# Graph network with two attention layers and three relational convolution layers

A Trainium2 kernel in raw Bass, and a series of changes to it. Each change is traced through the code, then its result is given.

`count_edges` has VectorE write one-hot tiles `hot_src` and `hot_key` into `acc`, and TensorE multiplies them into the count banks `cnt_ps`; `s_hot` and `s_free` pace the two engines tile by tile. In the same block ScalarE writes `h`, TensorE multiplies `hT` with `wu`, GPSIMD adds `x` and `bu` to `x2`, and SP stores counts and `x2` to DRAM. `norm_and_project` normalises each of the ten node tiles, projects it, and has VectorE form products in `prod` and reduce them to attention scores. `gat_attention`, `project2`, `update_x` and `rgcn` follow, each stage mostly with its own semaphores. Every engine has its own instruction stream, so inside a block only explicit semaphore waits order accesses by different engines to shared buffers.

## The inputs

The reference program's inputs, by name, type and shape:

~~~text
x: float32 [1250, 768]
src: int32 [21250]
dst: int32 [21250]
edge_type_3: int32 [21250]
node_type_3: int32 [1250]
L0_gnn_norm_g: float32 [768]
L0_gnn_norm_b: float32 [768]
L0_gnn_W1: float32 [768, 768]
L0_gnn_a_src1: float32 [4, 192]
L0_gnn_a_dst1: float32 [4, 192]
L0_gnn_b1: float32 [768]
L0_gnn_W2: float32 [768, 192]
L0_gnn_a_src2: float32 [2, 96]
L0_gnn_a_dst2: float32 [2, 96]
L0_gnn_b2: float32 [192]
L0_gnn_Wu: float32 [960, 768]
L0_gnn_bu: float32 [768]
L1_gnn_node_emb: float32 [3, 128]
L1_gnn_w_rel1: float32 [3, 896, 896]
L1_gnn_w_root1: float32 [896, 896]
L1_gnn_b1: float32 [896]
L1_gnn_w_rel2: float32 [3, 896, 768]
L1_gnn_w_root2: float32 [896, 768]
L1_gnn_b2: float32 [768]
L1_gnn_w_rel3: float32 [3, 768, 768]
L1_gnn_w_root3: float32 [768, 768]
L1_gnn_b3: float32 [768]
~~~

## The kernel

This version passes the check below. Parts that the changes do not touch are left out, as marked.

~~~python
from contextlib import ExitStack
import concourse.bass as bass
from concourse import mybir
ALU = mybir.AluOpType
ACT = mybir.ActivationFunctionType
AX = mybir.AxisListType
F32 = mybir.dt.float32
F32R = mybir.dt.float32r
BF16 = mybir.dt.bfloat16
I16 = mybir.dt.int16
I32 = mybir.dt.int32
P = 128
EPS = 1e-5
SLOPE = 0.2
NEG = -1e30
TYPE_STEP = 4096
GROUP = 32
def ds(start, size):
    return bass.ds(start, size)
def gnn_kernel(nc, A, out):
    N, D = A["x"].shape
    E = A["src"].shape[0]
    R, D1 = A["w_all1"].shape[0] - 1, A["w_all1"].shape[1]
    TD = A["L1_gnn_node_emb"].shape[1]
    H1, C1 = A["L0_gnn_a_src1"].shape
    H2, C2 = A["L0_gnn_a_src2"].shape
    T = -(-N // P)
    NP = T * P
    LAST = N - (T - 1) * P
    DK = D // P
    ET = -(-E // P)
    EA, EB = P * P, ET - P
    EFULL = E // P - P
    NG = NP // GROUP
    GC = R * GROUP
    QG = P // GROUP
    SB = 512 // GC
    assert SB * 2 >= T and D % P == 0 and T % 2 == 0 and EFULL >= 0
    root = ExitStack()
    def sb(ctx, name, shape, dt):
        return ctx.enter_context(nc.sbuf_tensor(name, shape, dt))
    def pb(ctx, name, shape, dt=F32):
        return ctx.enter_context(nc.psum_tensor(name, shape, dt))
    def sem(ctx, name):
        return ctx.enter_context(nc.semaphore(name))
    counts_dram = nc.dram_tensor("counts_scratch", [R, T, P, T * P], F32, kind="Internal").ap()
    x2_dram = nc.dram_tensor("x2_scratch", [NP, D], F32, kind="Internal").ap()
    arow_dram = [nc.dram_tensor(f"arow_scratch{i}", [H * T, P], F32, kind="Internal").ap()
                 for i, H in enumerate((H1, H2))]
    uvrow_dram = [nc.dram_tensor(f"uvrow_scratch{i}", [2 * H * T, P], F32, kind="Internal").ap()
                  for i, H in enumerate((H1, H2))]
    with root:
# ... lines 53 to 61 left out
        with gat:
            C0 = sb(gat, "C0", [P, T, NP], F32)
            sc1 = sb(gat, "scores1", [P, 2, H1, T], F32)
            with ExitStack() as first:
# ... lines 66 to 71 left out
                bu = sb(first, "bu", [P, D], F32)
                s_xpad, s_x, s_w, s_gb = (sem(first, n) for n in ("x_padded", "x_in", "w_in", "gb_in"))
                with ExitStack() as ctx:
                    count_edges(nc, A, ctx, sb, pb, sem, ident, inv_g, C0, acc, counts_dram, x2_dram, locals())
                with ExitStack() as ctx:
                    norm_and_project(nc, A, ctx, sb, pb, sem, ident, inv_g, inv, h1e, sc1, locals())
            neg = sb(gat, "neg", [P, T, NP], BF16)
            out1 = sb(gat, "out1", [P, T, D], F32)
            with ExitStack() as ctx:
# ... lines 81 to 83 left out
            wu_a = sb(gat, "wu_a", [P, D], F32)
            wu_b = sb(gat, "wu_b", [H2 * C2 - P, D], F32)
            with ExitStack() as ctx:
                project2(nc, A, ctx, sb, pb, sem, ident, out1, h2e, locals())
            out2 = out1[:, :, 0:H2 * C2]
            with ExitStack() as ctx:
                gat_attention(nc, A, ctx, sb, pb, sem, ident, C0, neg, h2e, out2, H2, C2, "2",
                              arow_dram[1], uvrow_dram[1], None, locals())
            with ExitStack() as ctx:
                update_x(nc, A, ctx, sb, pb, sem, ident, out2, x2_dram, locals())
        with ExitStack() as ctx:
            rgcn(nc, A, ctx, sb, pb, sem, ident, inv, x2_dram, counts_dram, out, locals())
def count_edges(nc, A, ctx, sb, pb, sem, ident, inv_g, C0, acc, counts_dram, x2_dram, dims):
    T, NP, ET, EA, EB, EFULL = (dims[k] for k in ("T", "NP", "ET", "EA", "EB", "EFULL"))
    NG, GC, QG, SB, R, E = (dims[k] for k in ("NG", "GC", "QG", "SB", "R", "E"))
    STEP = 6
    VISITS = -(-ET // STEP)
    COUNT_BITS = VISITS.bit_length()
    RANGE_BITS = ET.bit_length() + COUNT_BITS
    INVERSE = (1 << 16) // STEP + 1
    assert all(x * INVERSE >> 16 == x // STEP for x in range(ET + STEP))
    PAIR = 2 * QG
    raw = acc[:, 0, 0:6 * P].bitcast(I32).rearrange("p (a h e) -> p a h e", a=3, h=2)
    hot_src = acc[:, 5:T].rearrange("p t d -> p (t d)")[:, 0:STEP * NP // 2].bitcast(BF16).rearrange(
        "p (a n) -> p a n", a=STEP)
    hot_key = acc[:, 1, 0:STEP * GC // 2].bitcast(BF16).rearrange("p (a n) -> p a n", a=STEP)
    D, DK = dims["D"], dims["DK"]
    HALF = D // 2
    h, hT, x2 = (acc[:, i, 0:D] for i in (2, 3, 4))
    x, wu, bu, eps, x_mv, x_st = (dims[k] for k in ("x", "wu", "bu", "eps", "x_mv", "x2_st"))
    s_xpad, s_x, s_w, s_gb = (dims[k] for k in ("s_xpad", "s_x", "s_w", "s_gb"))
    edges = sb(ctx, "edges_f", [P, 3, 2, P], F32)
    key = edges[:, 2]
    src_col = sb(ctx, "src_col", [P, 2 * P], F32)
    key_col = sb(ctx, "key_col", [P, 2 * P], F32)
    iota_src = sb(ctx, "iota_src", [P, NP], I16)
    iota_key = sb(ctx, "iota_key", [P, NG * GC], I16)
    ones = sb(ctx, "count_ones", [P, P], F32)
    ones_b = sb(ctx, "count_ones_b", [P, 1], BF16)
    span = sb(ctx, "tile_span", [P, 2, 2], F32)
    span_b = sb(ctx, "tile_span_b", [P, 2, 2, NG], F32)
    jcol = sb(ctx, "jcol", [NG, ET], F32)
    gcol = sb(ctx, "gcol", [NG, 2], F32)
    tri = sb(ctx, "tri", [NG, NG], F32)
    hit = edges[0:NG, 0:2].rearrange("g a h p -> g (a h p)")[:, 0:3 * ET].rearrange("g (m j) -> g m j", m=3)
    rng = sb(ctx, "rng", [NG, 6], F32)
    rng_i = sb(ctx, "rng_i", [NG, 2], I32)
    spans_i = sb(ctx, "spans_i", [1, 2 * NG], I32)
    shifted = sb(ctx, "shifted", [1, NG], I32)
    table = sb(ctx, "table", [1, NG], I32)
    stage = [sb(ctx, f"count_stage{i}", [P, R, T, P], F32R) for i in range(2)]
    zero_b = sb(ctx, "zero_b", [P, 512], BF16)
    cnt_ps = [[pb(ctx, f"cnt_ps{i}{b}", [P, 512]) for b in range(2)] for i in range(2)]
    misc = pb(ctx, "misc_ps", [P, 512])
# ... lines 138 to 150 left out
    def ranges(eng):
        def read(g):
            word = eng.value_load(table[0:1, ds(g, 1)], min_val=0, max_val=(NG * VISITS << RANGE_BITS) - 1)
            return (word % (1 << RANGE_BITS) // (1 << COUNT_BITS), word % (1 << COUNT_BITS),
                    word // (1 << RANGE_BITS))
        return read
    with nc.Block() as block:
        @block.sync
        def _(sp):
# ... lines 160 to 173 left out
            sp.dma_start(x[0:LAST, T - 1, :], A["x"][(T - 1) * P:]).then_inc(s_x, 16)
            sp.dma_start(wu[:], A["L0_gnn_Wu"][0:D].rearrange("(k p) n -> p k n", p=P)).then_inc(s_w, 16)
            sp.dma_start(bu[:], A["L0_gnn_bu"].rearrange("(a d) -> a d", a=1).to_broadcast([P, D])).then_inc(s_w, 16)
            with nc.allow_non_contiguous_dma(reason="two vectors of one column per feature tile"):
                sp.dma_start(gb[:, 0, :], A["L0_gnn_norm_g"].rearrange("(k p) -> p k", p=P)).then_inc(s_gb, 16)
                sp.dma_start(gb[:, 1, :], A["L0_gnn_norm_b"].rearrange("(k p) -> p k", p=P)).then_inc(s_gb, 16)
            sp.dma_start(w1[:], A["L0_gnn_W1"].rearrange("(k p) n -> p k n", p=P)).then_inc(s_gb, 16)
            for half in range(2):
                sp.sem_inc(s_out[half], 16 * R)
            with sp.Fori(0, T // 2) as t2:
                for half in range(2):
                    sp.wait_ge(s_copied, PAIR * t2 + QG * (half + 1) + 2)
                    for r in range(R):
                        sp.dma_start(counts_dram[r, ds(2 * t2 + half, 1)].rearrange("o p n -> (o p) n"),
                                     stage[half][:, r].rearrange("p t d -> p (t d)").bitcast(F32)).then_inc(s_out[half], 16)
                    sp.wait_ge(s_x2, 2 * t2 + half + 1)
                    sp.dma_start(x2_dram[ds((2 * t2 + half) * P, P), :], x2).then_inc(s_kept, 16)
            for half in range(2):
                sp.wait_ge(s_out[half], 16 * R * (T // 2 + 1))
            sp.wait_ge(s_kept, 16 * (T + 1))
        @block.gpsimd
        def _(pool):
            pool.memset(dims["x"][:, T - 1, :], 0.0).then_inc(dims["s_xpad"], 1)
            pool.memset(ones[:], 1.0).then_inc(s_const, 1)
            pool.memset(eps[:], EPS).then_inc(s_const, 1)
            pool.memset(zero_b[:], 0.0).then_inc(s_const, 1)
            pool.iota(iota_src[:], [[1, NP]], base=0, channel_multiplier=0,
                      allow_small_or_imprecise_dtypes=True).then_inc(s_const, 1)
            pool.iota(iota_key[:].rearrange("p (g r i) -> p g r i", g=NG, r=R),
                      [[GROUP, NG], [TYPE_STEP, R], [1, GROUP]], base=0, channel_multiplier=0,
                      allow_small_or_imprecise_dtypes=True).then_inc(s_const, 1)
            pool.iota(jcol[:], [[1, ET]], base=0, channel_multiplier=0,
                      allow_small_or_imprecise_dtypes=True).then_inc(s_const, 1)
            pool.iota(gcol[:], [[GROUP - 1, 2]], base=0, channel_multiplier=GROUP,
                      allow_small_or_imprecise_dtypes=True).then_inc(s_const, 1)
            pool.wait_ge(s_const, 2)
            pool.affine_select(out=ident[:], in_=ones[:], compare_op=ALU.is_equal, fill=0.0, base=0,
                               pattern=[[-1, P]], channel_multiplier=1).then_inc(s_const, 1)
            pool.affine_select(out=tri[:], in_=ones[0:NG, 0:NG], compare_op=ALU.is_ge, fill=0.0, base=-1,
                               pattern=[[1, NG]], channel_multiplier=-1).then_inc(s_const, 1)
            pool.sem_inc(s_c0, 2)
            with pool.Fori(0, T // 2) as t2:
                for half in range(2):
                    t = 2 * t2 + half
                    pool.wait_ge(s_copied, PAIR * t2 + QG * (half + 1) + 2)
                    cols = C0[:, :, ds(t * P, P)]
                    st = stage[half]
                    pool.tensor_tensor(cols, st[:, 0].bitcast(F32), st[:, 1].bitcast(F32), ALU.add)
                    pool.drain()
                    pool.tensor_tensor(cols, cols, st[:, 2].bitcast(F32), ALU.add)
                    pool.drain()
                    diag = C0[:, ds(t, 1), ds(t * P, P)].rearrange("p o d -> p (o d)")
                    pool.tensor_tensor(diag, diag, ident[:], ALU.add).then_inc(s_c0, 1)
                    pool.wait_ge(s_yc, t + 2)
                    pool.tensor_tensor(x2, x2, x[:, ds(t, 1), :].rearrange("p o d -> p (o d)"), ALU.add)
                    pool.drain()
                    pool.tensor_tensor(x2, x2, bu[:], ALU.add).then_inc(s_x2, 1)
        N_CONST = 9
        @block.vector
        def _(dve):
            nc.vector.memset(raw[:, 0, 1, :], -1)
            nc.vector.memset(raw[:, 1, 1, :], NP - 1)
            nc.vector.memset(raw[:, 2, 1, :], R).then_inc(s_pad, 1)
            dve.wait_ge(s_load, 16 * 3 * (1 + (EFULL > 0) + (EB > EFULL)))
            step = 0
            nc.vector.tensor_copy(edges[:], raw[:]).then_inc(s_dve, 1)
            step += 1
            dve.wait_ge(s_dve, step)
            nc.vector.scalar_tensor_tensor(key, edges[:, 2], float(TYPE_STEP), edges[:, 1],
                                           ALU.mult, ALU.add).then_inc(s_edge_f, 1)
            nc.vector.tensor_reduce(span[:, :, 0:1], edges[:, 1], AX.X, ALU.min)
            nc.vector.tensor_reduce(span[:, :, 1:2], edges[:, 1], AX.X, ALU.max).then_inc(s_dve, 1)
            step += 1
# ... lines 247 to 257 left out
            dve.wait_ge(s_bc, 1)
            nc.vector.tensor_scalar(hit[:, 0], deg[0:NG, 0:ET], gcol[:, 1:2], None, ALU.is_le).then_inc(s_dve, 1)
            step += 1
            dve.wait_ge(s_dve, step)
# ... lines 262 to 264 left out
            dve.wait_ge(s_dve, step)
            nc.vector.scalar_tensor_tensor(hit[:, 0], jcol[:], 1.0, hit[:, 1], ALU.add, ALU.mult)
            nc.vector.tensor_scalar(hit[:, 2], jcol[:], -1.0, float(2 * P), ALU.mult, ALU.add).then_inc(s_dve, 1)
            step += 1
            dve.wait_ge(s_dve, step)
            nc.vector.tensor_tensor(hit[:, 2], hit[:, 2], hit[:, 1], ALU.mult).then_inc(s_dve, 1)
            step += 1
            dve.wait_ge(s_dve, step)
            nc.vector.tensor_reduce(rng[:, 3:4], hit[:, 0], AX.X, ALU.max)
            nc.vector.tensor_reduce(rng[:, 4:5], hit[:, 2], AX.X, ALU.max).then_inc(s_dve, 1)
            step += 1
            dve.wait_ge(s_dve, step)
            nc.vector.tensor_scalar(rng[:, 1:2], rng[:, 3:4], 1.0, None, ALU.max)
            nc.vector.tensor_scalar(rng[:, 5:6], rng[:, 4:5], -1.0, float(2 * P), ALU.mult, ALU.add).then_inc(s_dve, 1)
            step += 1
            dve.wait_ge(s_dve, step)
            nc.vector.scalar_tensor_tensor(rng[:, 0:1], rng[:, 1:2], -1.0, rng[:, 5:6],
                                           ALU.add, ALU.min).then_inc(s_dve, 1)
            step += 1
            dve.wait_ge(s_dve, step)
            nc.vector.tensor_tensor(rng[:, 3:4], rng[:, 1:2], rng[:, 0:1], ALU.subtract).then_inc(s_dve, 1)
            step += 1
            dve.wait_ge(s_dve, step)
            nc.vector.tensor_scalar(rng_i[:, 0:1], rng[:, 3:4], float(STEP - 1), float(INVERSE), ALU.add,
                                    ALU.mult).then_inc(s_dve, 1)
            step += 1
            dve.wait_ge(s_dve, step)
            nc.vector.tensor_scalar(rng_i[:, 1:2], rng_i[:, 0:1], 16, None, ALU.logical_shift_right).then_inc(s_dve, 1)
            step += 1
            dve.wait_ge(s_dve, step)
            nc.vector.tensor_copy(rng[:, 3:4], rng_i[:, 1:2]).then_inc(s_dve, 1)
            step += 1
            dve.wait_ge(s_dve, step)
            nc.vector.scalar_tensor_tensor(rng[:, 2:3], rng[:, 0:1], float(1 << COUNT_BITS), rng[:, 3:4], ALU.mult,
                                           ALU.add).then_inc(s_row, 1)
            dve.wait_ge(s_pre, 1)
            nc.vector.tensor_copy(spans_i[:], misc[0:1, 0:2 * NG]).then_inc(s_dve, 1)
            step += 1
            dve.wait_ge(s_dve, step)
# ... lines 304 to 323 left out
            with dve.Fori(0, NG) as g:
                first, visits, before = read(g)
                with dve.Fori(0, visits) as i:
                    for tile in range(STEP):
                        dve.wait_ge(s_free, STEP * (before + i) + tile + 1)
                        j = nc.s_assert_within(
                            first + STEP * i + tile, 0, ET + STEP - 2,
# ... lines 331 to 333 left out
                        nc.vector.tensor_scalar(hot_key[:, tile], iota_key[:, ds(g * GC, GC)],
                                                key_col[:, ds(j, 1)], None, ALU.is_equal).then_inc(s_hot, 1)
            dve.wait_ge(s_group, NG)
            nc.vector.tensor_scalar(inv_g[:], deg[0:GC, 0:NG].rearrange("k (t q) -> k q t", q=QG), 1.0, None,
# ... lines 338 to 341 left out
        def _(act):
# ... lines 343 to 348 left out
            with act.Fori(0, T // 2) as t2:
                for q in range(PAIR):
                    half, part = q // QG, q % QG
                    t = 2 * t2 + half
                    if part == 0:
                        nc.scalar.activation(h, x[:, ds(t, 1), :].rearrange("p o d -> p (o d)"), ACT.Relu,
                                             bias=x_mv[:, 4, ds(t, 1)], scale=x_mv[:, 3, ds(t, 1)]).then_inc(s_h, 1)
                    act.wait_ge(s_group, PAIR * t2 + q + 1)
                    if part == 0:
# ... lines 358 to 371 left out
                    if part == QG - 1:
                        act.wait_ge(s_y, t + 1)
                        act.wait_ge(s_kept, 16 * (t + 1))
                        nc.scalar.copy(x2.rearrange("p (c n) -> p c n", c=2), y[:, :, 0:HALF]).then_inc(s_yc, 1)
        @block.tensor
        def _(pe):
# ... lines 378 to 384 left out
            for m in range(2):
                nc.tensor.matmul(deg[0:NG, 256 * m:256 * m + P], span_b[:, 0, m, :], ident[:], start=True, stop=True)
                last = nc.tensor.matmul(deg[0:NG, 256 * m + P:256 * m + ET], span_b[:, 1, m, :],
                                        ident[:, 0:ET - P],
                                        start=True, stop=True)
            last.then_inc(s_bc, 1)
            pe.wait_ge(s_row, 1)
            pe.wait_ge(s_cols, 1)
            nc.tensor.matmul(misc[0:1, 0:NG], rng[:, 2:3], ident[0:NG, 0:NG], start=True, stop=True)
            nc.tensor.matmul(misc[0:1, NG:2 * NG], rng[:, 3:4], tri[:], start=True, stop=True).then_inc(s_pre, 1)
            pe.sem_inc(s_free, STEP)
            pe.wait_ge(s_table, 2)
            nc.tensor.matmul(deg[0:GC, 0:NG], zero_b[:, 0:GC], zero_b[:, 0:NG], start=True, stop=False,
                             skip_group_check=True)
            read = ranges(pe)
            pe.sem_inc(s_yc, 1)
            assert DK == 6 and HALF + P <= 512 and DK == 2 * (QG - 1)
            with pe.Fori(0, T) as t:
                for q in range(QG):
                    g = QG * t + q
                    bank = cnt_ps[q % 2]
                    pe.wait_ge(s_copied, g + 1)
                    for b in range(2):
                        nc.tensor.matmul(bank[b][:, 0:2], zero_b[:, 0:P], zero_b[:, 0:2], start=True, stop=False,
                                         skip_group_check=True)
                    first, visits, before = read(g)
                    with pe.Fori(0, visits) as i:
                        for tile in range(STEP):
                            pe.wait_ge(s_hot, STEP * (before + i) + tile + 1)
                            for s in range(T):
                                b, c = s // SB, s % SB
                                nc.tensor.matmul(bank[b][:, c * GC:(c + 1) * GC],
                                                 hot_src[:, tile, s * P:(s + 1) * P], hot_key[:, tile],
                                                 start=False, stop=True, skip_group_check=True)
                            nc.tensor.matmul(deg[0:GC, ds(g, 1)], hot_key[:, tile], ones_b[:], start=False, stop=True,
                                             skip_group_check=True).then_inc(s_free, 1)
                    pe.matmul(deg[0:GC, 0:2], zero_b[:, 0:GC], zero_b[:, 0:2], start=False, stop=True,
                              skip_group_check=True).then_inc(s_group, 1)
                    if q == 0:
                        pe.wait_ge(s_h, t + 1)
                        pe.wait_ge(s_yc, t + 1)
                        for k in range(DK):
                            to = misc[:, k * P:(k + 1) * P] if k < 4 else y[:, k - 4, HALF:HALF + P]
                            last = nc.tensor.transpose(to, h[:, k * P:(k + 1) * P], ident[:])
                        last.then_inc(s_turn, 1)
                    else:
                        pe.wait_ge(s_hT, t + 1)
                        pe.wait_ge(s_w, 32)
                        for k in (2 * q - 2, 2 * q - 1):
                            for c in range(2):
                                last = nc.tensor.matmul(y[:, c, 0:HALF], hT[:, k * P:(k + 1) * P],
                                                        wu[:, k, c * HALF:(c + 1) * HALF], start=(k == 0),
                                                        stop=(k == DK - 1), skip_group_check=True)
                        if q == QG - 1:
                            last.then_inc(s_y, 1)
def norm_and_project(nc, A, ctx, sb, pb, sem, ident, inv_g, inv, h1e, sc1, dims):
    T, D, DK, H1, C1, R, QG = (dims[k] for k in ("T", "D", "DK", "H1", "C1", "R", "QG"))
    HALF = D // 2
    HH = H1 // 2
    x, w1, gb, s_gb, eps, x_mv = (dims[k] for k in ("x", "w1", "gb", "s_gb", "eps", "x_mv"))
    a_bc = sb(ctx, "a_bc1", [P, 2, H1, C1], F32)
    prod = sb(ctx, "h1_a", [P, 2, H1, C1], F32)
    h = [sb(ctx, f"h{i}", [P, D], F32) for i in range(2)]
# ... lines 448 to 453 left out
    s_inv = sem(ctx, "inv_in")
    s_ab, s_prod, s_seen, s_score = (sem(ctx, n) for n in ("a1_in", "h1_a_done", "steps_seen", "scores_done"))
    s_d, s_var, s_sd, s_h, s_xhat = (sem(ctx, n) for n in ("dve_step", "var_ready", "sd_ready", "h_again", "xhat_ready"))
    s_turn, s_xT, s_h1p, s_h1 = (sem(ctx, n) for n in ("xhat_turned", "xT_ready", "h1_done", "h1_copied"))
    s_ones = sem(ctx, "h1_ones")
    with nc.Block() as block:
        @block.sync
        def _(sp):
            for i, name in enumerate(("src", "dst")):
                sp.dma_start(a_bc[:, i].rearrange("p h c -> p (h c)"),
                             A[f"L0_gnn_a_{name}1"].rearrange("(a h) c -> a (h c)", a=1)
                             .to_broadcast([P, H1 * C1])).then_inc(s_ab, 16)
            for q in range(QG):
                for r in range(R):
                    sp.dma_start(inv[q * GROUP:(q + 1) * GROUP, r, :],
                                 inv_g[r * GROUP:(r + 1) * GROUP, q, :]).then_inc(s_inv, 16)
            sp.wait_ge(s_inv, 16 * QG * R)
        @block.gpsimd
        def _(pool):
            pool.memset(h1e[:, :, :, C1:C1 + 1], 1.0).then_inc(s_ones, 1)
        @block.vector
        def _(dve):
            def front(t, i):
                dve.wait_ge(s_h, t + 1)
                for c in range(2):
                    last = nc.vector.bn_stats(st[:, i, c, :], h[i][:, c * HALF:(c + 1) * HALF])
                last.then_inc(s_d, 1)
                dve.wait_ge(s_d, 2 * t + 1)
                dve.sem_inc(s_seen, 1)
                nc.vector.bn_aggr(mv[:, i, 0:2], st[:, i].rearrange("p c s -> p (c s)")).then_inc(s_var, 1)
                dve.wait_ge(s_sd, t + 1)
                nc.vector.reciprocal(mv[:, i, 3:4], mv[:, i, 2:3]).then_inc(s_d, 1)
                dve.wait_ge(s_d, 2 * t + 2)
                if not isinstance(t, int):
                    dve.wait_ge(s_turn, t - 1)
                nc.vector.tensor_scalar(xhat[i][:], h[i][:], mv[:, i, 0:1], mv[:, i, 3:4],
                                        ALU.subtract, ALU.mult).then_inc(s_xhat, 1)
            def scores(t):
                dve.wait_ge(s_ab, 32)
                dve.wait_ge(s_h1, t + 3)
                dve.wait_ge(s_score, t + 1)
                ht = h1e[:, ds(t, 1), :, 0:C1].rearrange("p o h c -> p (o h) c")
                for w in range(2):
                    last = nc.vector.tensor_tensor(prod[:, w], ht, a_bc[:, w], ALU.mult)
                last.then_inc(s_prod, 1)
                dve.wait_ge(s_prod, t + 1)
                dve.sem_inc(s_seen, 1)
                nc.vector.tensor_reduce(sc1[:, :, :, ds(t, 1)], prod[:], AX.X, ALU.add).then_inc(s_score, 1)
            dve.sem_inc(s_score, 1)
            front(0, 0)
            front(1, 1)
            with dve.Fori(0, T // 2 - 1) as t2:
                for i in range(2):
                    front(2 * t2 + i + 2, i)
                    scores(2 * t2 + i)
            for i in range(2):
                scores(T - 2 + i)
        @block.scalar
        def _(act):
            act.wait_ge(s_gb, 48)
            def front(t, i):
                nc.scalar.activation(h[i][:], x[:, ds(t, 1), :].rearrange("p o d -> p (o d)"), ACT.Relu,
                                     bias=x_mv[:, 4, ds(t, 1)], scale=x_mv[:, 3, ds(t, 1)]).then_inc(s_h, 1)
                act.wait_ge(s_var, t + 1)
                nc.scalar.activation(mv[:, i, 2:3], mv[:, i, 1:2], ACT.Sqrt, bias=eps[:]).then_inc(s_sd, 1)
# ... lines 519 to 524 left out
            def take(t, i):
                act.wait_ge(s_h1p, t + 1)
                dst = h1e[:, ds(t, 1), :, 0:C1].rearrange("p o h c -> p (o h) c")
                for c in range(2):
                    last = nc.scalar.copy(dst[:, c * HH:(c + 1) * HH, :],
# ... lines 530 to 543 left out
        def _(pe):
            pe.wait_ge(s_gb, 48)
            pe.sem_inc(s_h1, 2)
            def turned(t, i):
                pe.wait_ge(s_xhat, t + 1)
                for k in range(DK):
                    last = nc.tensor.transpose(turn[i][:, k * P:(k + 1) * P], xhat[i][:, k * P:(k + 1) * P], ident[:])
                last.then_inc(s_turn, 1)
            def product(t, i):
                pe.wait_ge(s_xT, t + 1)
                pe.wait_ge(s_h1, t + 1)
                for k in range(DK):
                    for c in range(2):
                        last = nc.tensor.matmul(hp[i][:, c, 0:HALF], xT[i][:, k, :], w1[:, k, c * HALF:(c + 1) * HALF],
                                                start=(k == 0), stop=(k == DK - 1))
                last.then_inc(s_h1p, 1)
            turned(0, 0)
            with pe.Fori(0, T // 2 - 1) as t2:
                for i in range(2):
                    turned(2 * t2 + i + 1, 1 - i)
                    product(2 * t2 + i, i)
            turned(T - 1, 1)
            product(T - 2, 0)
            product(T - 1, 1)
def gat_attention(nc, A, ctx, sb, pb, sem, ident, C0, neg, he, o, H, C, n, arow_dram, uvrow_dram, scores, dims):
    T, NP = dims["T"], dims["NP"]
    HT = H * T
    W = 5
# ... lines 572 to 597 left out
    with nc.Block() as block:
        @block.sync
        def _(sp):
            if not given:
                for i, name in enumerate(("src", "dst")):
                    sp.dma_start(a_bc[:, i].rearrange("p h c -> p (h c)"),
                                 A[f"L0_gnn_a_{name}{n}"].rearrange("(a h) c -> a (h c)", a=1)
                                 .to_broadcast([P, H * C])).then_inc(s_ab, 16)
            sp.dma_start(b_bc[:].rearrange("p h c -> p (h c)"),
                         A[f"L0_gnn_b{n}"].rearrange("(a d) -> a d", a=1).to_broadcast([P, H * C])).then_inc(s_b, 16)
            sp.wait_ge(s_row, 1)
            sp.dma_start(arow_dram, arow[:]).then_inc(s_rst, 16)
            sp.wait_ge(s_rst, 16)
            sp.dma_start(big[:, 0:H, :].rearrange("p h n -> p (h n)"),
                         arow_dram.rearrange("(a r) p -> a (r p)", a=1).to_broadcast([P, HT * P])).then_inc(s_abc, 16)
            rows = uvrow_dram.rearrange("(h r) p -> h (r p)", h=H)
            for h in range(H):
                sp.wait_ge(s_row, 2 + h)
                sp.dma_start(uvrow_dram[2 * T * h:2 * T * (h + 1)], uvrow[:, h]).then_inc(s_rst, 16)
                sp.wait_ge(s_rst, 16 * (h + 2))
                if h >= 2:
                    sp.wait_ge(s_z, T * (h - 1))
                sp.dma_start(uv_bc[h % 2][:].rearrange("p w n -> p (w n)"),
                             rows[h:h + 1].to_broadcast([P, 2 * NP])).then_inc(s_uvin[h % 2], 16)
        def turned(t):
            return tp[:, 0:NP] if t % 2 else acc[:].rearrange("p t c -> p (t c)")[:, 1024:1024 + NP]
        @block.gpsimd
        def _(pool):
            if given:
                pool.memset(beyond[:], -NEG).then_inc(s_beyond, 1)
        @block.vector
        def _(dve):
# ... lines 630 to 647 left out
            for heads in (range(0, min(2, H)), *(range(h, h + 1) for h in range(2, H))):
# ... lines 649 to 655 left out
                for h in heads:
                    nc.vector.tensor_tensor(top[:, h], top[:, h], sc[:, 1, h], ALU.add).then_inc(s_d, 1)
                    dve.wait_ge(s_d, 2 * h + 1)
                    nc.vector.scalar_tensor_tensor(mx[:, h], top[:, h], SLOPE, top[:, h], ALU.mult,
# ... lines 660 to 664 left out
            def exponent(i):
# ... lines 666 to 669 left out
                nc.vector.scalar_tensor_tensor(big[:, i % W], uv_bc[h % 2][:, 0], sc[:, 0, h, k:k + 1],
                                               big[:, i % W], ALU.add, ALU.max).then_inc(s_z, 1)
            def take(h):
                dve.wait_ge(s_used, T * (h + 1))
# ... lines 674 to 677 left out
                for t in range(T):
                    nc.vector.scalar_tensor_tensor(o[:, t, h * C:(h + 1) * C], acc[:, t, 0:C], rden[:, t:t + 1],
                                                   b_bc[:, h], ALU.mult, ALU.add).then_inc(s_o, 1)
            exponent(0)
            for i in range(HT):
# ... lines 683 to 685 left out
                nc.vector.scalar_tensor_tensor(big[:, i % W], big[:, i % W], 1.0, C0[:, i % T], ALU.min,
                                               ALU.mult).then_inc(s_w, 1)
                if i % T == 1 and i > T:
                    take(i // T - 1)
            take(H - 1)
        @block.scalar
        def _(act):
            act.wait_ge(s_tr, 1)
            nc.scalar.copy(arow[:], acc[0:HT, 0, 0:P]).then_inc(s_row, 1)
            if given:
                act.wait_ge(s_beyond, 1)
                for t in range(T):
                    act.wait_ge(s_ct, t + 1)
                    nc.scalar.activation(neg[:, t, :], turned(t), ACT.Relu, bias=beyond[:], scale=NEG).then_inc(s_neg, 1)
            for h in range(H):
                act.wait_ge(s_tr, 2 + h)
                nc.scalar.copy(uvrow[:, h], tp[0:2 * T, 512 * (h % 2):512 * (h % 2) + P]).then_inc(s_row, 1)
            act.wait_ge(s_uv, H)
            def linear(i):
                h, k = i // T, i % T
                if k == 0:
                    act.wait_ge(s_uvin[h % 2], 16 * (h // 2 + 1))
                if i >= W:
                    act.wait_ge(s_used, i - W + 1)
                nc.scalar.activation(big[:, i % W], uv_bc[h % 2][:, 1], ACT.Identity,
                                     bias=sc2[:, h, k:k + 1]).then_inc(s_lin, 1)
            linear(0)
            linear(1)
            for i in range(HT):
                if i + 2 < HT:
                    linear(i + 2)
                act.wait_ge(s_z, i + 1)
                nc.scalar.activation(big[:, i % W], big[:, i % W], ACT.Exp).then_inc(s_e, 1)
        @block.tensor
        def _(pe):
# ... lines 721 to 739 left out
            for h in range(H):
                for k in range(T):
                    pe.wait_ge(s_w, h * T + k + 1)
                    for t in range(T):
                        if h and k == 0 and t % 2 == 0:
# ... lines 745 to 749 left out
def project2(nc, A, ctx, sb, pb, sem, ident, out1, h2e, dims):
# ... lines 751 to 757 left out
    with nc.Block() as block:
        @block.sync
        def _(sp):
            sp.dma_start(w2[:], A["L0_gnn_W2"].rearrange("(k p) n -> p k n", p=P)).then_inc(s_w, 16)
            acc, wa, wb, x2_dram = (dims[k] for k in ("acc", "wu_a", "wu_b", "x2_dram"))
            sp.dma_start(acc[:, :, 0:D], x2_dram.rearrange("(t p) d -> p t d", p=P)).then_inc(dims["s_xin"], 16)
            sp.dma_start(wa[:], A["L0_gnn_Wu"][D:D + P]).then_inc(dims["s_wu2"], 16)
            sp.dma_start(wb[:], A["L0_gnn_Wu"][D + P:D + H2 * C2]).then_inc(dims["s_wu2"], 16)
        @block.gpsimd
        def _(pool):
            pool.memset(h2e[:, :, :, C2:C2 + 1], 1.0).then_inc(s_one, 1)
        @block.tensor
        def _(pe):
            pe.wait_ge(s_w, 16)
            def turn(t):
                if t >= 2:
                    pe.wait_ge(s_oT, t - 1)
                for k in range(DK):
                    last = nc.tensor.transpose(tp[t % 2][:, k * P:(k + 1) * P], out1[:, t, k * P:(k + 1) * P], ident[:])
                last.then_inc(s_tr, 1)
            turn(0)
            for t in range(T):
                if t + 1 < T:
                    turn(t + 1)
                pe.wait_ge(s_oT, t + 1)
                if t >= 2:
                    pe.wait_ge(s_h2, t - 1)
                for k in range(DK):
                    last = nc.tensor.matmul(hp[t % 2][:, 0:H2 * C2], oT[t % 2][:, k, :], w2[:, k, :],
                                            start=(k == 0), stop=(k == DK - 1))
                last.then_inc(s_mm, 1)
        @block.scalar
        def _(act):
            for t in range(T):
                act.wait_ge(s_tr, t + 1)
                if t >= 2:
                    act.wait_ge(s_mm, t - 1)
                nc.scalar.copy(oT[t % 2][:].rearrange("p k n -> p (k n)"), tp[t % 2][:, 0:D]).then_inc(s_oT, 1)
        @block.vector
        def _(dve):
            for t in range(T):
                dve.wait_ge(s_mm, t + 1)
                nc.vector.tensor_copy(h2e[:, t, :, 0:C2],
                                      hp[t % 2][:, 0:H2 * C2].rearrange("p (h c) -> p h c", h=H2)).then_inc(s_h2, 1)
def update_x(nc, A, ctx, sb, pb, sem, ident, out2, x2_dram, dims):
    T, D, HC = dims["T"], dims["D"], dims["H2"] * dims["C2"]
    HALF = D // 2
# ... lines 805 to 812 left out
    with nc.Block() as block:
        @block.sync
        def _(sp):
            for t in range(T):
                sp.wait_ge(s_x2, t + 1)
                sp.dma_start(x2_dram[t * P:(t + 1) * P], acc[:, t, 0:D]).then_inc(s_kept, 16)
        @block.tensor
        def _(pe):
            pe.wait_ge(s_w, 32)
            def turn(t):
                if t >= 2:
                    pe.wait_ge(s_oT, t - 1)
                nc.tensor.transpose(tp[t % 2][:, 0:P], out2[:, t, 0:P], ident[:])
                nc.tensor.transpose(tp[t % 2][0:K1, P:2 * P], out2[:, t, P:HC], ident[:]).then_inc(s_tr, 1)
            turn(0)
            for t in range(T):
                if t + 1 < T:
                    turn(t + 1)
                pe.wait_ge(s_oT, t + 1)
                if t >= 2:
                    pe.wait_ge(s_x2, t - 1)
                for c in range(2):
                    dst = y[t % 2][:, 512 * c:512 * c + HALF]
                    nc.tensor.matmul(dst, oa[t % 2][:], wa[:, c * HALF:(c + 1) * HALF], start=True, stop=False)
                    last = nc.tensor.matmul(dst, ob[t % 2][:], wb[:, c * HALF:(c + 1) * HALF], start=False, stop=True)
                last.then_inc(s_mm, 1)
        @block.scalar
        def _(act):
            for t in range(T):
                act.wait_ge(s_tr, t + 1)
                if t >= 2:
                    act.wait_ge(s_mm, t - 1)
                nc.scalar.copy(oa[t % 2][:], tp[t % 2][:, 0:P])
                nc.scalar.copy(ob[t % 2][:], tp[t % 2][0:K1, P:2 * P]).then_inc(s_oT, 1)
        @block.vector
        def _(dve):
            for t in range(T):
                dve.wait_ge(s_mm, t + 1)
                if t == 0:
                    dve.wait_ge(s_xin, 16)
                p = acc[:, t, 0:D].rearrange("p (c n) -> p c n", c=2)
                nc.vector.tensor_tensor(p, p, y[t % 2][:].rearrange("p (c n) -> p c n", c=2)[:, :, 0:HALF],
                                        ALU.add).then_inc(s_x2, 1)
                dve.wait_ge(s_x2, t + 1)
                for c in range(2):
                    nc.vector.bn_stats(st[:, t, c, :], acc[:, t, c * HALF:(c + 1) * HALF])
def rgcn(nc, A, ctx, sb, pb, sem, ident, inv, x2_dram, counts_dram, out, dims):
    T, NP, N, D, DK, LAST, R = (dims[k] for k in ("T", "NP", "N", "D", "DK", "LAST", "R"))
    TD, D1 = dims["TD"], dims["D1"]
    KT = [D1 // P, D1 // P, DK]
    NO = [D1, D, D]
    NC = [n // 2 for n in NO]
    L = len(KT)
    KM, NM = max(KT), max(NC)
    TASKS, AGGS = 2 * (R + 1), 2 * R
    LAG = 2
    CS, BANKS = 5, 4
# ... lines 870 to 887 left out
    def agg_bank(i):
        return aps[:, (i % BANKS) // 2, 512 * (i % 2):512 * (i % 2) + 512]
# ... lines 890 to 899 left out
    def piece(l, q, k):
        return piece0[l] + KT[l] * q + k
    def slot(l, parity, k):
        return (KT[l] * parity + k) % 2
# ... lines 904 to 910 left out
    with nc.Block() as block:
# ... lines 912 to 949 left out
        def _(pool):
            pool.memset(acc[0:R, T - 1, D:D + P].bitcast(I32), 0).then_inc(s_set, 1)
            pool.memset(eps[:], EPS).then_inc(s_set, 1)
            pool.iota(part_id[:], [[1, 1]], base=0, channel_multiplier=1,
                      allow_small_or_imprecise_dtypes=True).then_inc(s_set, 1)
            for l in range(L):
                if l:
                    pool.wait_ge(s_bi, l)
                pool.dma_start(bias[:, 0:NO[l]], A[f"L1_gnn_b{l + 1}"].rearrange("(a d) -> a d", a=1)
                               .to_broadcast([P, NO[l]])).then_inc(s_bias, 16)
                with pool.Fori(0, R) as r:
                    for c in range(2):
                        for t in range(T):
                            g = AGGS * l + 2 * r + c
                            pool.wait_ge(s_aps, T * g + t + 1)
                            pool.sem_inc(s_granted, 1)
                            pool.dma_start(cnt[:, t % CS, :].bitcast(F32),
                                           counts_dram[ds(r, 1), t].rearrange("o p n -> (o p) n")
                                           ).then_inc(s_cnt[t % CS], 16)
        @block.tensor
        def _(pe):
            pe.sem_inc(s_aps, CS)
            pe.wait_ge(s_emb, 48)
            def turn(l, t):
                kt = KT[l]
                if l == 0:
                    pe.wait_ge(s_h, t + 1)
                    pe.wait_ge(s_hot, 1)
                else:
                    pe.wait_ge(s_tfree, T * (TASKS * l - 1) + t + 1 + BANKS)
# ... lines 980 to 1001 left out
            def transform(l, q, parity):
                for m in range(T):
                    transform_tile(l, q, parity, m, (wh, wl))
# ... lines 1005 to 1031 left out
        def _(act):
# ... lines 1033 to 1035 left out
            act.wait_ge(s_aff, 1)
            act.wait_ge(s_kept, 16 * T)
            def split_piece(l, pair, parity, k, w=wh):
                i = slot(l, parity, k)
# ... lines 1040 to 1082 left out
        def _(dve):
# ... lines 1084 to 1095 left out
            hot = acc[0:R, :, D:D + P]
            nc.vector.tensor_scalar(hot, hot.bitcast(I32), part_id[:], None, ALU.is_equal).then_inc(s_hot, 1)
            def split_piece(l, q, parity, k, w=(wh, wl)):
                dve.wait_ge(s_wh, piece(l, q, k) + 1)
# ... lines 1100 to 1118 left out
            def add_root(l, c, t):
# ... lines 1120 to 1122 left out
                a = acc[:, t, c * NC[l]:(c + 1) * NC[l]]
                nc.vector.tensor_tensor(a, tps[:, (T * c + t) % BANKS, 0:NC[l]], a, ALU.add).then_inc(s_tfree, 1)
            def lo_part(l, r, c):
                for m in range(T):
# ... lines 1127 to 1130 left out
            def add_means(l, r, c, nxt):
                for t in range(T):
# ... lines 1133 to 1137 left out
                    nc.vector.scalar_tensor_tensor(a, agg_bank(T * c + t)[:, 0:NC[l]], inv[:, ds(r, 1), t], a,
                                                   ALU.mult, ALU.add).then_inc(s_afree, 1)
            for t in range(T + 1):
                if t < KT[0]:
# ... lines 1142 to 1144 left out
            for l in range(L):
# ... lines 1146 to 1154 left out
                for m in range(T + LAG):
# ... lines 1156 to 1162 left out
                    elif m >= LAG:
# ... lines 1164 to 1166 left out
                        nc.vector.scalar_tensor_tensor(acc[:, t, 0:D], acc[:, t, 0:D], 0.0,
                                                       cnt[:, t % CS, 0:D].bitcast(F32), ALU.max,
                                                       ALU.add).then_inc(s_fin, 1)
_OUT = ((1250, 768), "float32")
def kernel(**inputs):
# ... lines 1172 to 1179 left out
    for name, value in inputs.items():
        a = np.ascontiguousarray(value)
        arrays[f"in_{name}"] = a
        aps[name] = nc.dram_tensor(f"in_{name}", a.shape, mybir.dt.from_np(a.dtype), kind="ExternalInput").ap()
    out = nc.dram_tensor("out", _OUT[0], F32, kind="ExternalOutput").ap()
# ... lines 1185 to 1188 left out
~~~

## The check

Each version is built for the chip and then run in the instruction-level simulator with its race detector on. The run must end, and the outputs must be finite and agree with the reference within bounds. A version can fail by a data race (a PSUM bank conflict among them), a semaphore race, a deadlock, NaN or inf, wrong values, a read of memory that it has not written, or a refusal by the build. The simulator fills memory that was never written with NaN and refuses most reads of bytes that still belong to an earlier tile.

## Change 1, to the kernel above

~~~diff
--- before.py
+++ after.py
@@ -491,7 +491,6 @@
             def scores(t):
                 dve.wait_ge(s_ab, 32)
                 dve.wait_ge(s_h1, t + 3)
-                dve.wait_ge(s_score, t + 1)
                 ht = h1e[:, ds(t, 1), :, 0:C1].rearrange("p o h c -> p (o h) c")
                 for w in range(2):
                     last = nc.vector.tensor_tensor(prod[:, w], ht, a_bc[:, w], ALU.mult)
~~~

The change removes the wait on s_score at the head of scores in norm_and_project, leaving the increments of s_score in place. Two things are to be checked: whether each tensor_tensor into prod is ordered after the previous step's tensor_reduce has read prod, and whether the increments of s_score, the sem_inc and the tensor_reduce's, stay ordered among themselves with that wait gone.

`scores(t)` writes `prod` with two `tensor_tensor` products, waits for them with `dve.wait_ge(s_prod, t + 1)`, and then a `tensor_reduce` reads all of `prod`. That reduce signals only `s_score`. With 1250 nodes T is 10, so the loop runs 4 trips and covers steps 0 to 7. Between those steps stands a `front`, whose `bn_stats` is queued behind the reduce; VectorE's queue is strict FIFO, so the `s_d` wait covers the reduce.

After the loop, step 8 follows step 7 directly. Its waits on `s_ab` and `s_h1` come before the products, but nothing that signals is queued behind step 7's reduce. The newest proof is step 7's `s_prod` wait, which stops at the products. The Trainium skill (VectorE: DVE Perf Modes) says the flush between two instructions is no data-visibility fence.

The seed runs before `front(0, 0)`, and each reduce's increment follows an `s_prod` wait on products queued behind the previous reduce, so `s_score` stays ordered. The unordered write to `prod` in step 8 is a data race.

Verdict: it fails with a data race.

Result: the version failed with a data race.

~~~text
RaceCondition: Single-core race (core 0)
WRITE(h1_a) without proper synchronization with prior op READ(h1_a) which is DVE instruction #620, but this WRITE is only synchronized with DVE instructions through #619.
Prior Instruction I-1258 : DVE TensorReduce out=[dt.float32@scores1_set:R[DVE_tmp_1261][[80, 128], [10, 8]]] in=[dt.float32@h1_a_set:[[1536, 128], [192, 8], [1, 192]]] op=AluOpType.add axis=AxisListType.X  update:S[scores_done]++1
Current Instruction I-1267 : DVE TensorTensor wait:S[h1_copied]>=11 out=[dt.float32@h1_a_set:[[1536, 128], [1, 768]]] in=[dt.float32@acc_set+6176:[[8960, 128], [193, 4], [1, 192]], dt.float32@a_bc1_set:[[1536, 128], [1, 768]]] op=AluOpType.mult 
~~~

## Change 2, to the kernel above

~~~diff
--- before.py
+++ after.py
@@ -96,20 +96,20 @@
 def count_edges(nc, A, ctx, sb, pb, sem, ident, inv_g, C0, acc, counts_dram, x2_dram, dims):
     T, NP, ET, EA, EB, EFULL = (dims[k] for k in ("T", "NP", "ET", "EA", "EB", "EFULL"))
     NG, GC, QG, SB, R, E = (dims[k] for k in ("NG", "GC", "QG", "SB", "R", "E"))
-    STEP = 6
+    STEP = 3
     VISITS = -(-ET // STEP)
     COUNT_BITS = VISITS.bit_length()
     RANGE_BITS = ET.bit_length() + COUNT_BITS
-    INVERSE = (1 << 16) // STEP + 1
-    assert all(x * INVERSE >> 16 == x // STEP for x in range(ET + STEP))
+    THIRD = (1 << 16) // STEP + 1
+    assert all(x * THIRD >> 16 == x // STEP for x in range(ET + STEP))
     PAIR = 2 * QG
     raw = acc[:, 0, 0:6 * P].bitcast(I32).rearrange("p (a h e) -> p a h e", a=3, h=2)
-    hot_src = acc[:, 5:T].rearrange("p t d -> p (t d)")[:, 0:STEP * NP // 2].bitcast(BF16).rearrange(
+    hot_src = acc[:, 2:5].rearrange("p t d -> p (t d)")[:, 0:STEP * NP // 2].bitcast(BF16).rearrange(
         "p (a n) -> p a n", a=STEP)
     hot_key = acc[:, 1, 0:STEP * GC // 2].bitcast(BF16).rearrange("p (a n) -> p a n", a=STEP)
     D, DK = dims["D"], dims["DK"]
     HALF = D // 2
-    h, hT, x2 = (acc[:, i, 0:D] for i in (2, 3, 4))
+    h, hT, x2 = (acc[:, i, 0:D] for i in (5, 6, 7))
     x, wu, bu, eps, x_mv, x_st = (dims[k] for k in ("x", "wu", "bu", "eps", "x_mv", "x2_st"))
     s_xpad, s_x, s_w, s_gb = (dims[k] for k in ("s_xpad", "s_x", "s_w", "s_gb"))
     edges = sb(ctx, "edges_f", [P, 3, 2, P], F32)
@@ -285,7 +285,7 @@
             nc.vector.tensor_tensor(rng[:, 3:4], rng[:, 1:2], rng[:, 0:1], ALU.subtract).then_inc(s_dve, 1)
             step += 1
             dve.wait_ge(s_dve, step)
-            nc.vector.tensor_scalar(rng_i[:, 0:1], rng[:, 3:4], float(STEP - 1), float(INVERSE), ALU.add,
+            nc.vector.tensor_scalar(rng_i[:, 0:1], rng[:, 3:4], float(STEP - 1), float(THIRD), ALU.add,
                                     ALU.mult).then_inc(s_dve, 1)
             step += 1
             dve.wait_ge(s_dve, step)
@@ -405,7 +405,8 @@
                     bank = cnt_ps[q % 2]
                     pe.wait_ge(s_copied, g + 1)
                     for b in range(2):
-                        nc.tensor.matmul(bank[b][:, 0:2], zero_b[:, 0:P], zero_b[:, 0:2], start=True, stop=False,
+                        nc.tensor.matmul(bank[b][:, 0:min(SB, T - b * SB) * GC], zero_b[:, 0:P],
+                                         zero_b[:, 0:min(SB, T - b * SB) * GC], start=True, stop=False,
                                          skip_group_check=True)
                     first, visits, before = read(g)
                     with pe.Fori(0, visits) as i:
~~~

The change halves STEP to 3, moves hot_src to acc rows 2 to 4 and h, hT and x2 to rows 5 to 7, renames INVERSE, and widens the zero matmuls. Two things are to be checked: whether hot_src shares no live bytes of acc with h, hT or x2, and whether every count derived from STEP, in s_hot, s_free and the table words, agrees across engines.

`hot_src` takes `0:STEP * NP // 2`, which is 3 * 1280 / 2 = 1920 float32 columns, from rows 2 to 4 of `acc`. A row holds at least D = 768 columns, so three rows hold at least 2304 and the slice ends before row 5. `h`, `hT` and `x2` are rows 5, 6 and 7, `raw` is row 0, and `hot_key` is 144 columns of row 1. No bytes are shared.

VectorE adds 1 to `s_hot` per tile, and TensorE waits for `STEP * (before + i) + tile + 1`. TensorE seeds `s_free` with 3 and adds 1 per tile; VectorE waits for the same expression, so a slot is rewritten only after the previous visit's matmuls on it.

The word fields come from `COUNT_BITS` and `RANGE_BITS`, and both engines decode them with the same `ranges`. `THIRD` is 21846, and the assert proves that it divides by 3. A zero matmul covers 5 * 96 = 480 columns, inside `zero_b` and its bank, and the visits add onto zeros. The counts agree.

Verdict: it passes the check.

Result: the version passed the check.

## Change 3, on top of change 2

~~~diff
--- before.py
+++ after.py
@@ -109,7 +109,7 @@
     hot_key = acc[:, 1, 0:STEP * GC // 2].bitcast(BF16).rearrange("p (a n) -> p a n", a=STEP)
     D, DK = dims["D"], dims["DK"]
     HALF = D // 2
-    h, hT, x2 = (acc[:, i, 0:D] for i in (5, 6, 7))
+    h, hT, x2 = (acc[:, i, 0:D] for i in (2, 3, 4))
     x, wu, bu, eps, x_mv, x_st = (dims[k] for k in ("x", "wu", "bu", "eps", "x_mv", "x2_st"))
     s_xpad, s_x, s_w, s_gb = (dims[k] for k in ("s_xpad", "s_x", "s_w", "s_gb"))
     edges = sb(ctx, "edges_f", [P, 3, 2, P], F32)
~~~

The change puts h, hT and x2 in acc rows 2, 3 and 4, while hot_src stays in acc[:, 2:5]. Two things are to be checked: whether h, hT and x2 occupy no bytes of hot_src while both are live, and whether the semaphores order every write to h, hT and x2 against the vector writes and matmul reads of hot_src.

`hot_src` is 3 * 1280 / 2 = 1920 float32 columns counted from the start of row 2. Its tile 0 is 1280 bf16 values, the first 640 columns of that row. `h` is now columns 0 to 767 of the same row, so all of tile 0 lies inside `h`. Both are in use from the first group on, so the bytes are shared while live.

At `part == 0` ScalarE issues its Relu into `h` ahead of `act.wait_ge(s_group, PAIR * t2 + q + 1)`. VectorE's wait before filling a tile is on `s_free`, which TensorE seeds with 3 and raises after each tile's matmuls. TensorE first looks at `h` through `pe.wait_ge(s_h, t + 1)`, which stands at `q == 0` after all visits of group 0.

No `s_free` count raised during group 0's visits therefore says anything about the Relu for tile 0. VectorE's one-hots and ScalarE's Relu can land in either order in the same 640 columns, and a count matmul can read activations as one-hots. The two writes race.

Verdict: it fails with a data race.

Result: the version failed with a data race.

~~~text
RaceCondition: Single-core race (core 0)
WRITE(acc) without proper synchronization with prior op WRITE(acc) which is Activation instruction #2, but this WRITE is only synchronized with Activation instructions through #1.
Prior Instruction I-451 : ACT Activation out=[dt.float32@acc_set+1792:[[8960, 128], [1, 768]]] in=[dt.float32@x_set:R[Activation_tmp_437][[7680, 128], [1, 768]], dt.float32@x_mean_var_set:R[Activation_tmp_443][[50, 128], [1, 1]], dt.float32@x_mean_var_set:R[Activation_tmp_449][[50, 128], [1, 1]], 0] func=ActivationFunctionType.Relu  update:S[h_ready]++1
[cut]
~~~

## Change 4, on top of change 2

~~~diff
--- before.py
+++ after.py
@@ -492,7 +492,6 @@
             def scores(t):
                 dve.wait_ge(s_ab, 32)
                 dve.wait_ge(s_h1, t + 3)
-                dve.wait_ge(s_score, t + 1)
                 ht = h1e[:, ds(t, 1), :, 0:C1].rearrange("p o h c -> p (o h) c")
                 for w in range(2):
                     last = nc.vector.tensor_tensor(prod[:, w], ht, a_bc[:, w], ALU.mult)
~~~

With STEP at 3, the change drops the wait on s_score that precedes the products in scores, in norm_and_project. Two things are to be checked: whether the increments of s_score remain ordered without a wait between them, and whether the tensor_reduce of one step has finished reading prod before the next step's tensor_tensor writes it, including in the two calls after the loop.

The seed `dve.sem_inc(s_score, 1)` is issued before `front(0, 0)`, and every other increment belongs to a `tensor_reduce` on the same engine. Before each reduce stands `dve.wait_ge(s_prod, t + 1)`, met only by products queued behind the previous reduce. VectorE's queue is strict FIFO, so one seed and ten reduces count in order. STEP does not enter here.

In the loop each `scores` is preceded by a `front`. Its `bn_stats` is queued behind the previous reduce, and its wait on `s_d` proves that reduce before the next products. With T = 10 the 4 trips end with `front(9, 1)` and step 7. The calls for steps 8 and 9 come without a `front`.

Step 8's products follow step 7's reduce with waits only on `s_ab` and `s_h1`. The reduce signals `s_score` alone, and that signal is now unread. VectorE is proven only through step 7's products. `prod[:, 0]` can be rewritten while the reduce still reads it, and step 9 repeats this against step 8. That is a data race on `prod`.

Verdict: it fails with a data race.

Result: the version failed with a data race.

~~~text
RaceCondition: Single-core race (core 0)
WRITE(h1_a) without proper synchronization with prior op READ(h1_a) which is DVE instruction #614, but this WRITE is only synchronized with DVE instructions through #613.
Prior Instruction I-1051 : DVE TensorReduce out=[dt.float32@scores1_set:R[DVE_tmp_1054][[80, 128], [10, 8]]] in=[dt.float32@h1_a_set:[[1536, 128], [192, 8], [1, 192]]] op=AluOpType.add axis=AxisListType.X  update:S[scores_done]++1
Current Instruction I-1060 : DVE TensorTensor wait:S[h1_copied]>=11 out=[dt.float32@h1_a_set:[[1536, 128], [1, 768]]] in=[dt.float32@acc_set+6176:[[8960, 128], [193, 4], [1, 192]], dt.float32@a_bc1_set:[[1536, 128], [1, 768]]] op=AluOpType.mult 
~~~

## Change 5, on top of change 2

~~~diff
--- before.py
+++ after.py
@@ -492,7 +492,6 @@
             def scores(t):
                 dve.wait_ge(s_ab, 32)
                 dve.wait_ge(s_h1, t + 3)
-                dve.wait_ge(s_score, t + 1)
                 ht = h1e[:, ds(t, 1), :, 0:C1].rearrange("p o h c -> p (o h) c")
                 for w in range(2):
                     last = nc.vector.tensor_tensor(prod[:, w], ht, a_bc[:, w], ALU.mult)
@@ -500,7 +499,6 @@
                 dve.wait_ge(s_prod, t + 1)
                 dve.sem_inc(s_seen, 1)
                 nc.vector.tensor_reduce(sc1[:, :, :, ds(t, 1)], prod[:], AX.X, ALU.add).then_inc(s_score, 1)
-            dve.sem_inc(s_score, 1)
             front(0, 0)
             front(1, 1)
             with dve.Fori(0, T // 2 - 1) as t2:
~~~

The change removes both the wait on s_score in scores and the sem_inc that seeded s_score before the loop in norm_and_project. Two things are to be checked: whether no remaining wait depends on the count that s_score loses, and whether each tensor_tensor into prod is ordered after the preceding tensor_reduce has read it.

The deleted `dve.wait_ge(s_score, t + 1)` asked for 1 before step 0, and the deleted `dve.sem_inc(s_score, 1)` supplied it. In VectorE's block `scores` still waits on `s_ab`, `s_h1` and `s_prod`, and `front` on `s_h`, `s_d`, `s_sd` and `s_turn`. None of these counts loses an increment, so step 0 is not held up by the missing seed.

Each step's two products fill `prod`, `s_prod` confirms them, and the reduce then reads all of it. For steps 0 to 6 the next products come after a `front`, whose `bn_stats` sits behind the reduce in VectorE's strict FIFO and is waited for through `s_d`. That orders those reuses.

T is 10, so `scores(T - 2 + i)` issues steps 8 and 9 back to back after the loop. Between step 7's reduce and step 8's first product no VectorE instruction signals anything, and the reduce's own increment of `s_score` has no reader in this block. The last confirmed instruction is step 7's second product. Step 8 writes `prod` under an unconfirmed read, a data race.

Verdict: it fails with a data race.

Result: the version failed with a data race.

~~~text
RaceCondition: Single-core race (core 0)
WRITE(h1_a) without proper synchronization with prior op READ(h1_a) which is DVE instruction #614, but this WRITE is only synchronized with DVE instructions through #613.
Prior Instruction I-1050 : DVE TensorReduce out=[dt.float32@scores1_set:R[DVE_tmp_1053][[80, 128], [10, 8]]] in=[dt.float32@h1_a_set:[[1536, 128], [192, 8], [1, 192]]] op=AluOpType.add axis=AxisListType.X  update:S[scores_done]++1
Current Instruction I-1059 : DVE TensorTensor wait:S[h1_copied]>=11 out=[dt.float32@h1_a_set:[[1536, 128], [1, 768]]] in=[dt.float32@acc_set+6176:[[8960, 128], [193, 4], [1, 192]], dt.float32@a_bc1_set:[[1536, 128], [1, 768]]] op=AluOpType.mult 
~~~
